# A change to a kernel

A Trainium2 kernel in raw Bass. Each change is traced through the code before it is run; then its result is given, and at the end why.

## The inputs

From the reference program:

~~~python
kernel_name = 'mk_gnn_ffn_d1_gnn_r8_4c4149'
~~~

The reference program's inputs, by name, type and shape:

~~~text
x: float32 [6250, 256]
src: int32 [100000]
dst: int32 [100000]
edge_weight1: float32 [100000, 1]
L0_gnn_mW1: float32 [513, 256]
L0_gnn_mb1: float32 [256]
L0_gnn_ln_g: float32 [256]
L0_gnn_ln_b: float32 [256]
L0_gnn_mW2: float32 [256, 256]
L0_gnn_mb2: float32 [256]
L0_gnn_uW1: float32 [512, 256]
L0_gnn_ub1: float32 [256]
L0_gnn_uW2: float32 [256, 256]
L0_gnn_ub2: float32 [256]
L0_ffn_router_w: float32 [8, 256]
L0_ffn_w1: float32 [8, 256, 256]
L0_ffn_b1: float32 [8, 256]
L0_ffn_w2: float32 [8, 256, 256]
L0_ffn_b2: float32 [8, 256]
~~~

## The kernel

This version passes the check below. Parts that the changes do not touch are left out, as marked.

~~~python
from contextlib import ExitStack
import concourse.bass as bass
from concourse import mybir
F32 = mybir.dt.float32
F32R = mybir.dt.float32r
BF16 = mybir.dt.bfloat16
I32 = mybir.dt.int32
U32 = mybir.dt.uint32
ALU = mybir.AluOpType
ACT = mybir.ActivationFunctionType
AX_X = mybir.AxisListType.X
ds = bass.ds
P = 128
D = 256
KC = D // P
# ... lines 16 to 31 left out
TILES = (EP * EC + (PIECE + 2 * (PACK - 1) + P - 1) * BINS) // P
GROUPS = -(-TILES // 2)
TILES = 2 * GROUPS
RING = 6
RUN = 3
LAND = 3
CHUNK = 2
CHUNKS = -(-GROUPS // CHUNK)
# ... lines 40 to 61 left out
def hold(engine, semaphore, value):
    engine.wait_ge(semaphore, value)
    engine.nop(nofuse=True)
# ... lines 65 to 68 left out
def gnn_ffn(nc, t, out):
    with ExitStack() as whole:
# ... lines 71 to 81 left out
        with ExitStack() as edges:
            kept = {
                "a_at": nc.sbuf_base,
                "a_hi": edges.enter_context(nc.sbuf_tensor("a_hi", [P, BINS, D], F32R)),
                "a_lo": edges.enter_context(nc.sbuf_tensor("a_lo", [P, BINS, D], F32R)),
                "slots": edges.enter_context(nc.sbuf_tensor("slots", [P, TILES + 2, 2], F32)),
                "w2_hi": edges.enter_context(nc.sbuf_tensor("w2_hi", [P, KC, D], F32R)),
                "w2_lo": edges.enter_context(nc.sbuf_tensor("w2_lo", [P, KC, D], F32R)),
                "iota": edges.enter_context(nc.sbuf_tensor("iota", [P, P], F32)),
                "node_no": edges.enter_context(nc.sbuf_tensor("node_no", [P, 8], F32)),
                "words_out": [edges.enter_context(nc.semaphore(f"words_out{b}")) for b in range(2)],
# ... lines 93 to 97 left out
        with ExitStack() as rest:
            def sb(name, shape, dt=F32):
                return rest.enter_context(nc.sbuf_tensor(name, shape, dt))
# ... lines 101 to 116 left out
def nodes_and_sort(nc, t, dram, node_rows, ident, kept):
    a_hi, a_lo, slots = kept["a_hi"], kept["a_lo"], kept["slots"]
    with ExitStack() as ctx:
        def sb(name, shape, dt=F32):
            return ctx.enter_context(nc.sbuf_tensor(name, shape, dt))
        used = []
        def sem(name):
            used.append(ctx.enter_context(nc.semaphore(name)))
            return used[-1]
        def psum(name):
            return ctx.enter_context(nc.psum_tensor(name, [P, 512], F32))
# ... lines 128 to 133 left out
        before = sb("before", [P, P])
# ... lines 135 to 192 left out
        size = early_sb("size", [P, BINS])
# ... lines 194 to 343 left out
        def _(sp):
            sp.wait_ge(pads_set, 3)
            for dst, name, landed in ((srci, "src", src_in), (dsti, "dst", dst_in), (wgt, "edge_weight1", wgt_in)):
                flat = t[name] if name != "edge_weight1" else t[name].rearrange("e o -> (e o)")
                for p0, p1 in ((0, 112), (112, EP - 1)):
                    sp.dma_start(dst[p0:p1, :], flat[p0 * EC:p1 * EC].rearrange("(p c) -> p c", c=EC)
                                 ).then_inc(landed, 16)
                sp.dma_start(dst[EP - 1:EP, 0:REAL], one_row(flat[(EP - 1) * EC:])).then_inc(landed, 16)
# ... lines 352 to 445 left out
        def _(act):
# ... lines 447 to 466 left out
            nc.scalar.activation(weight[:, 0:EC], wgt[:], ACT.Copy).then_inc(weights_placed, 1)
            for s, (p, k) in enumerate(stages):
# ... lines 469 to 474 left out
                nc.scalar.activation(pairs_of(weight_low, p, k), low, ACT.Copy).then_inc(low_saved, 1)
                act.wait_ge(lows_set, s + 1)
                nc.scalar.activation(sides(key[:], p, k)[1], pairs_of(key_max[:], p, k), ACT.Copy
# ... lines 478 to 480 left out
            nc.scalar.activation(by_word[:, :, :, 2].bitcast(F32R),
                                 weight[:, 0:PIECES * PIECE].rearrange("p (n e) -> p n e", e=PIECE), ACT.Copy
                                 ).then_inc(pay_part, 1)
            act.wait_ge(fields, 1)
            nc.scalar.activation(by_word[:, :, :, 1], row_int[:], ACT.Copy, bias=-1.0).then_inc(pay_ready, 1)
            act.wait_ge(fields, 2)
            nc.scalar.activation(by_word[:, :, :, 0], dst_int[:], ACT.Copy).then_inc(pay_ready, 1)
            act.wait_ge(pay_part, 1)
            nc.scalar.nop().then_inc(pay_ready, 1)
            def turned(i):
# ... lines 491 to 494 left out
                nc.scalar.activation(ht[:, k], ps_t[k].rearrange("p (c n) -> p c n", c=KC), ACT.Copy
                                     ).then_inc(ht_ready, 1)
            turned(0)
            for i in range(BINS):
# ... lines 499 to 501 left out
                nc.scalar.activation(a_hi[0:BIN, i, :], ps_a[i % 2][0:BIN, :], ACT.Copy).then_inc(a_hi_ready, 1)
            act.wait_ge(loose_in, 16)
            nc.scalar.activation(packed[:].rearrange("h (p e) w -> h p (e w)", e=PIECE - 1),
                                 loose[:, :, 1:PIECE, :].rearrange("h p e w -> h p (e w)"), ACT.Copy
                                 ).then_inc(loose_copied, 1)
            act.wait_ge(xh_part, BINS)
            nc.scalar.activation(node_rows[:].rearrange("p b f -> p (b f)"), zero[:].broadcast_to([P, BINS * XROW]),
                                 ACT.Copy)
            act.wait_ge(a_lo_ready, BINS)
            for b in range(1, BLOCKS, 2):
                n = min(P, TILES - b * P)
                act.wait_ge(by_tile_in[b], 16)
                nc.scalar.activation(words_by_tile[0:n, b],
                                     by_tile[0:n, b, :].rearrange("t (p w) -> t w p", w=WORDS)[:, 1:, :], ACT.Copy
                                     ).then_inc(words_odd, 1)
                act.wait_ge(by_tile_turned, b + 1)
                nc.scalar.activation(slots[:, b * P:b * P + n, :],
                                     ps_s[1][:, 0:2 * P].rearrange("p (w t) -> p t w", w=2)[:, 0:n, :], ACT.Copy
# ... lines 520 to 572 left out
        def _(dve):
# ... lines 574 to 777 left out
            nc.vector.tensor_copy(kept["w2_hi"][:], w2[:]).then_inc(w2_split, 1)
            dve.wait_ge(w2_split, 5)
            nc.vector.tensor_tensor(kept["w2_lo"][:], w2[:], kept["w2_hi"][:].bitcast(F32), ALU.subtract)
# ... lines 781 to 818 left out
            nc.vector.tensor_tensor(gap[:], pos[:], real_so_far[:], ALU.subtract).then_inc(packing, 1)
            dve.wait_ge(packing, 3)
            nc.vector.tensor_tensor(move[0][:], gap[:], real[:], ALU.mult).then_inc(packing, 1)
            dve.wait_ge(loose_copied, 1)
            d = 1
            step = 0
            while d < LOOSE:
                now, then = move[step % 2], move[1 - step % 2]
                done = 4 + 4 * step
                dve.wait_ge(packing, done)
                nc.vector.tensor_scalar(moves_now[:], now[:], step, 1, ALU.logical_shift_right, ALU.bitwise_and
                                        ).then_inc(packing, 1)
                dve.wait_ge(packing, done + 1)
                nc.vector.copy_predicated(
                    packed[:, 0:LOOSE - d, :],
                    moves_now[:, d:].rearrange("h (n o) -> h n o", o=1).broadcast_to([H, LOOSE - d, WORDS]),
                    packed[:, d:, :]).then_inc(packing, 1)
                nc.vector.scalar_tensor_tensor(out=then[:], in0=moves_now[:], scalar=0.0, in1=now[:],
                                               op0=ALU.is_equal, op1=ALU.mult).then_inc(packing, 1)
                dve.wait_ge(packing, done + 3)
                nc.vector.copy_predicated(then[:, 0:LOOSE - d], moves_now[:, d:], now[:, d:]).then_inc(packing, 1)
                d *= 2
                step += 1
            done = 4 + 4 * step
            nc.vector.tensor_scalar(beyond[:], pos[:], real_so_far[:, LOOSE - 1:LOOSE], None, ALU.is_gt
                                    ).then_inc(packing, 1)
            nc.vector.tensor_scalar(no_pack[:], pos[:].rearrange("h (n e) -> h n e", e=PACK)[:, :, 0],
                                    real_so_far[:, LOOSE - 1:LOOSE], None, ALU.is_gt).then_inc(packing, 1)
            dve.wait_ge(rests_spread, 3)
            nc.vector.tensor_scalar(pack_to[:], kept["iota"][0:H, 0:PACKS], pack_base[:, 0:1], None, ALU.add
                                    ).then_inc(packing, 1)
            dve.wait_ge(packing, done + 3)
            nc.vector.copy_predicated(packed[:, :, 1], beyond[:], none[:]).then_inc(packing, 1)
            dve.wait_ge(pack_consts, 3)
            nc.vector.copy_predicated(pack_to[:], no_pack[:], pack_far[:]).then_inc(packing, 1)
            dve.wait_ge(packing, done + 5)
            nc.vector.tensor_copy(pack_place[:], pack_to[:]).then_inc(pack_ready, 1)
            for b in range(0, BLOCKS, 2):
                n = min(P, TILES - b * P)
                dve.wait_ge(by_tile_in[b], 16)
                nc.vector.tensor_copy(words_by_tile[0:n, b],
                                      by_tile[0:n, b, :].rearrange("t (p w) -> t w p", w=WORDS)[:, 1:, :]
                                      ).then_inc(words_even, 1)
                dve.wait_ge(by_tile_turned, b + 1)
                nc.vector.tensor_copy(slots[:, b * P:b * P + n, :],
                                      ps_s[0][:, 0:2 * P].rearrange("p (w t) -> p t w", w=2)[:, 0:n, :]
                                      ).then_inc(slots_even, 1)
        return used
def messages(nc, dram, node_rows, ident, kept, used):
    a_hi, a_lo, slots, iota = kept["a_hi"], kept["a_lo"], kept["slots"], kept["iota"]
    w2_hi, w2_lo, node_no = kept["w2_hi"], kept["w2_lo"], kept["node_no"]
    with ExitStack() as ctx:
        def sb(name, shape, dt=F32):
            return ctx.enter_context(nc.sbuf_tensor(name, shape, dt))
        def sem(name):
            return ctx.enter_context(nc.semaphore(name))
        tile_bin = node_rows[BIN:BIN + 1].rearrange("p b f -> p (b f)")[:, 0:TABLE_P * TABLE_C].bitcast(I32)
        dst_row = sb("dst_row", [P, RING, 2], I32)
        st6 = sb("st6_m", [P, 2, 6])
        mv = sb("mv_m", [P, RING, 2, 2])
        rstd = sb("rstd_m", [P, RING, 2])
        moved = sb("moved", [P, RUN, 2])
        shift = sb("shift", [P, RING, 2])
        half = sb("half_m", [P, RUN, 2])
        onehot_t = sb("onehot_t", [P, HELD, CHUNK * 2 * P], F32R)
        landed = [sb(f"landed{r}", [P, 2, D]) for r in range(LAND)]
        rows = [sb(f"rows{r}", [P, 2, D]) for r in range(2)]
        t_hi = sb("t_hi", [P, 2, 2, KC, P], F32R)
        t_lo = sb("t_lo", [P, 2, 2, KC, P], F32R)
        msgs = [sb(f"msgs{r}", [P, 2, D]) for r in range(2)]
        rows += [sb(f"rows{r}", [P, 2, D]) for r in range(2, RING)]
        onehot = sb("onehot", [P, 3, 2, BIN])
        def psum(name, n=2, width=512):
            return [ctx.enter_context(nc.psum_tensor(f"{name}{k}", [P, width], F32)) for k in range(n)]
        ps_pre = psum("ps_pre")
        ps_rt = psum("ps_rt")
        ps_z = psum("ps_z")
        ps_agg = psum("ps_agg")
        table_in = sem("table_in")
        start = sem("start")
# ... lines 899 to 906 stand in the diff
        silu_ready = sem("silu_ready")
        tile_stats = sem("tile_stats")
        stats_ready = sem("stats_ready")
        eps_added = sem("eps_added")
        rstd_ready = sem("rstd_ready")
        mean_scaled = sem("mean_scaled")
        shift_ready = sem("shift_ready")
        norm_ready = sem("norm_ready")
        rows_turned = sem("rows_turned")
        hi_ready = sem("hi_ready")
        lo_ready = sem("lo_ready")
        z_ready = sem("z_ready")
        msg_ready = sem("msg_ready")
        part_ready = sem("part_ready")
        added = sem("added")
        block = ctx.enter_context(nc.Block())
        def pipeline(engine, step, last, turns=2):
            for n in range(2 * RING):
                step(n // RING, n % RING, lambda d: n - d >= 0)
            whole_turns = (GROUPS - 1) // (turns * RING) * turns
            with engine.Fori(2 // turns, whole_turns // turns) as j:
                for turn in range(turns):
                    for r in range(RING):
                        step(turns * j + turn if turns > 1 else j, r, lambda d: True)
            for n in range(whole_turns * RING, GROUPS + last):
                step(n // RING, n % RING, lambda d: n - d < GROUPS)
        def run_of(j, r, d):
            return RING // RUN * j + (r - d) // RUN, (r - d) % RING
        @block.sync
        def _(sp):
            sp.dma_start(tile_bin, one_row(dram["tile_bins"])).then_inc(table_in, 16)
            sp.wait_ge(kept["words_out"][0], 16)
            for c in range(CHUNKS):
                first = 2 * CHUNK * c
                last = min(first + 2 * CHUNK, TILES)
                if first < P <= last:
                    sp.wait_ge(kept["words_out"][1], 16 * (-(-TILES // P) - 1))
                if c >= HELD:
                    sp.wait_ge(a_gathered, CHUNK * (c - HELD + 1))
                size = (last - first) * P
                words = dram["tile_words"][:, first:last, :].rearrange("w t p -> w (t p)")
                sp.dma_start(onehot_t[0:BIN, c % HELD, 0:size].bitcast(F32), words[0:1, :].broadcast_to([BIN, size])
                             ).then_inc(words_in[c % HELD], 16)
                sp.dma_start(onehot_t[BIN:P, c % HELD, 0:size].bitcast(F32), words[1:3, :]
                             ).then_inc(words_in[c % HELD], 16)
            sp.wait_ge(table_in, 16)
        @block.gpsimd
        def _(pool):
            pool.sem_clear(range(used[0].num, used[-1].num + 1))
            nc.gpsimd.memset(half[:], -0.5).then_inc(start, 1)
            pool.wait_ge(start, 1)
            def step(j, r, live):
# ... lines 959 to 965 stand in the diff
                        nc.gpsimd.indirect_dma_start(
                            landed[r % LAND][:, i, :], None, dram["b_rows"],
                            bass.IndirectOffsetOnAxis(ap=dst_row[:, r, i:i + 1], axis=0)).then_inc(b_landed[r % LAND], 16)
                if live(5) and (r - 5) % RUN == 0:
                    m, s = run_of(j, r, 5)
                    ready = RUN * (m + 1)
                    hold(pool, stats_ready, min(ready, GROUPS) if isinstance(ready, int) else ready)
                    nc.gpsimd.tensor_scalar(mv[:, s:s + RUN, :, 1], mv[:, s:s + RUN, :, 1], 1.0, LN_EPS, ALU.mult,
                                            ALU.add).then_inc(eps_added, 1)
                    pool.wait_ge(eps_added, m + 1)
                    nc.gpsimd.tensor_tensor(rstd[:, s:s + RUN, :], mv[:, s:s + RUN, :, 1], half[:], ALU.pow
                                            ).then_inc(rstd_ready, 1)
            pipeline(pool, step, 5)
        @block.scalar
        def _(act):
            def place_rows(g, r, size):
                nc.scalar.activation(dst_row[:, r:r + size, :],
# ... lines 983 to 989 stand in the diff
                    size = min(RUN, GROUPS - n - RUN) if isinstance(n, int) else RUN
                    if size > 0:
                        place_rows(n + RUN, (r + RUN) % RING, size)
                if live(6):
                    g, q = n - 6, (r - 6) % RING
                    if (r - 6) % RUN == 0:
                        act.wait_ge(shift_ready, run_of(j, r, 6)[0] + 1)
                    for i in range(2):
                        nm = nc.scalar.activation(rows[q][:, i, :], rows[q][:, i, :], ACT.Identity,
                                                  bias=shift[:, q, i:i + 1], scale=rstd[:, q, i:i + 1])
                    nm.then_inc(norm_ready, 1)
                if live(8):
                    g, k = n - 8, (r - 8) % 2
                    act.wait_ge(z_ready, g + 1)
                    nc.scalar.activation(msgs[k][:], ps_z[k][:].rearrange("p (i n) -> p i n", i=2), ACT.Silu
                                         ).then_inc(msg_ready, 1)
                if live(6):
                    g, k = n - 6, (r - 6) % 2
                    if isinstance(n, int) and n == 6:
                        act.wait_ge(kept["words_out"][0], 16)
                        act.wait_ge(kept["words_out"][1], 16 * (-(-TILES // P) - 1))
                    act.wait_ge(rows_turned, g + 1)
                    if live(6 + 2) and not live(8):
                        act.wait_ge(z_ready, g - 1)
                    nc.scalar.activation(t_hi[:, k].rearrange("p i c e -> p (i c e)"), ps_rt[k][:], ACT.Copy
# ... lines 1015 to 1034 stand in the diff
                    b = [pe.value_load(tile_bin[0:1, ds(2 * (n - 1) + i, 1)], min_val=0, max_val=BINS - 1)
                         for i in range(2)]
                    g, k = n - 1, (r - 1) % 2
# ... lines 1038 to 1052 stand in the diff
                    pe.wait_ge(norm_ready, g + 1)
                    if live(6 + 2):
                        pe.wait_ge(lo_ready, g - 1)
                    for i in range(2):
                        for c in range(KC):
                            tr = pe.transpose(ps_rt[k][:, (i * KC + c) * P:(i * KC + c + 1) * P],
                                              rows[q][:, i, c * P:(c + 1) * P], ident[:])
                    tr.then_inc(rows_turned, 1)
                if live(9):
                    g, k, q = n - 9, (r - 9) % 2, (r - 9) % RING
                    pe.wait_ge(onehot_ready, g + 1)
                    pe.wait_ge(msg_ready, g + 1)
                    if live(9 + 2):
                        pe.wait_ge(added, 2 * (g - 1))
                    for i in range(2):
                        mm = pe.matmul(ps_agg[k][0:BIN, i * D:(i + 1) * D], onehot[:, q % 3, i, :], msgs[k][:, i, :],
                                       start=True, stop=True)
                    mm.then_inc(part_ready, 1)
                if live(7):
                    g, k = n - 7, (r - 7) % 2
                    pe.wait_ge(lo_ready, g + 1)
                    if live(7 + 2):
                        pe.wait_ge(msg_ready, g - 1)
                    for i in range(2):
                        z = ps_z[k][:, i * D:(i + 1) * D]
                        for c in range(KC):
                            pe.matmul(z, t_hi[:, k, i, c, :], w2_hi[:, c, :], start=(c == 0), stop=False)
                            pe.matmul(z, t_hi[:, k, i, c, :], w2_lo[:, c, :], start=False, stop=False)
                            mm = pe.matmul(z, t_lo[:, k, i, c, :], w2_hi[:, c, :], start=False, stop=(c == KC - 1))
                    mm.then_inc(z_ready, 1)
            pipeline(pe, step, 9)
        @block.vector
        def _(dve):
            dve.wait_ge(table_in, 16)
            bin_regs = [dve.alloc_register(f"bin{k}") for k in range(4)]
            bins = {}
            def step(j, r, live):
                n = RING * j + r
                b = [bins.get(2 * (r % 2) + i) for i in range(2)]
                def add_sums(i):
                    g = n - 10
                    dve.wait_ge(part_ready, g + 1)
                    if i or live(10 + 1):
                        dve.wait_ge(added, 2 * g + i)
                    sums = node_rows[0:BIN, ds(b[i], 1), 0:D]
                    nc.vector.tensor_tensor(sums, sums, ps_agg[r % 2][0:BIN, i * D:(i + 1) * D]
                                            .rearrange("p (o f) -> p o f", o=1), ALU.add).then_inc(added, 1)
                if live(6) and (r - 6) % RUN == 0:
                    m, s = run_of(j, r, 6)
                    dve.wait_ge(rstd_ready, m + 1)
                    nc.vector.tensor_tensor(moved[:], mv[:, s:s + RUN, :, 0], rstd[:, s:s + RUN, :], ALU.mult
                                            ).then_inc(mean_scaled, 1)
                if live(0) and r % CHUNK == 0:
                    held = r // CHUNK % HELD
                    size = 2 * P * (min(CHUNK, GROUPS - n) if isinstance(n, int) else CHUNK)
                    dve.wait_ge(words_in[held], 32 * (RING // CHUNK // HELD * j + r // (CHUNK * HELD) + 1))
                    rows_of = onehot_t[0:BIN, held, 0:size]
                    nc.vector.tensor_scalar(rows_of, rows_of.bitcast(F32), node_no[0:BIN, 0:1], None, ALU.is_equal
                                            ).then_inc(onehot_t_ready, 1)
                if live(6) and (r - 6) % RUN == 0:
                    m, s = run_of(j, r, 6)
                    dve.wait_ge(mean_scaled, m + 1)
                    nc.vector.tensor_scalar(shift[:, s:s + RUN, :], moved[:], -1.0, 1.0, ALU.mult, ALU.add
                                            ).then_inc(shift_ready, 1)
                if live(10):
                    if r % 2 == 0:
                        dve.load(bin_regs, tile_bin[0:1, ds(2 * (n - 10), 4)])
                        for k in range(4):
                            bins[k] = dve.snap(bin_regs[k], min_val=0, max_val=BINS - 1)
                        b = [bins[0], bins[1]]
                    add_sums(0)
                if live(7):
                    g, q = n - 7, (r - 7) % RING
                    if live(7 + 3):
                        dve.wait_ge(part_ready, g - 3 + 1)
                    nc.vector.tensor_tensor(
                        onehot[:, q % 3],
                        iota[:, 0:BIN].rearrange("p (o n) -> p o n", o=1).broadcast_to([P, 2, BIN]),
                        slots[:, ds(2 * g, 2), 1:2].broadcast_to([P, 2, BIN]), ALU.is_equal).then_inc(onehot_ready, 1)
                if live(10):
                    add_sums(1)
                if live(2):
                    g, q = n - 2, (r - 2) % RING
                    dve.wait_ge(silu_ready, g + 1)
                    if live(2 + 1):
                        dve.wait_ge(stats_ready, g)
                    for i in range(2):
                        nc.vector.bn_stats(st6[:, i, :], rows[q][:, i, :]).then_inc(tile_stats, 1)
                if live(7):
                    g, k = n - 7, (r - 7) % 2
                    dve.wait_ge(hi_ready, g + 1)
                    if live(2):
                        dve.wait_ge(tile_stats, 2 * (n - 2) + 2)
                    nc.vector.tensor_tensor(t_lo[:, k].rearrange("p i c e -> p (i c e)"), ps_rt[k][:],
                                            t_hi[:, k].rearrange("p i c e -> p (i c e)").bitcast(F32),
                                            ALU.subtract).then_inc(lo_ready, 1)
                if live(2):
                    g, q = n - 2, (r - 2) % RING
                    if not live(7):
                        dve.wait_ge(tile_stats, 2 * g + 2)
# ... lines 1153 to 1158 stand in the diff
    E = EXPERTS
    with ExitStack() as ctx:
        def sb(name, shape, dt=F32):
            return ctx.enter_context(nc.sbuf_tensor(f"{name}_up", shape, dt))
        def sem(name):
            return ctx.enter_context(nc.semaphore(name))
        def psum(name):
            return ctx.enter_context(nc.psum_tensor(name, [P, 512], F32))
        u1b = sb("u1b", [P, KC, D])
        u2 = sb("u2", [P, KC, D])
        rw = sb("rw", [P, KC, E])
        u_row = sb("u_row", [P, R, D])
        xh_row = sb("xh_row", [P, R, D])
        agg_t = sb("agg_t", [P, TURNED, KC, BIN])
        act1 = sb("act1", [P, R, D])
        act1_t = sb("act1_t", [P, TURNED, KC, BIN])
        x1 = sb("x1", [P, R, D])
        h2_t = sb("h2_t", [P, TURNED, KC, BIN])
        st6 = sb("st6_u", [P, R, 6])
        ids = sb("ids", [P, 2, BINS])
        mv, gain = spread["mv"], spread["gain"]
        rstd = sb("rstd_u", [P, BINS])
        half = sb("half_u", [P, 2])
        blank = sb("blank", [P, E, 2, XROW])
        logits = sb("logits", [P, BINS, E])
        pcol = sb("pcol", [P, 1])
        before = sb("before_u", [P, P])
        ones = sb("ones_u", [P, P])
        real = sb("real", [P, 1])
        index = sb("index", [P, BATCH, E])
        region = sb("region", [P, BATCH, E])
        left = sb("left", [P, BATCH, E])
        work = sb("work_r", [P, BATCH, E])
        low = sb("low", [P, BATCH])
        best = sb("best", [P, 2, BINS])
        prob = sb("prob", [P, BINS, E])
        total = sb("total", [P, BINS])
        both_p = sb("both_p", [P, BINS])
        hot = [[sb(f"hot{k}_{i}", [P, BATCH, E]) for k in range(2)] for i in range(2)]
        both = [sb(f"both{i}", [P, BATCH, E]) for i in range(2)]
        earlier = sb("earlier", [P, BINS + 1, E])
        place_f = sb("place_f", [P, 2, BATCH])
        place = sb("place", [P, 2, BINS], I32)
        tri = sb("tri", [1, E, E])
        tile_k = sb("tile_k", [1, MOE_TILES, E])
        tile_256k = sb("tile_256k", [1, MOE_TILES])
        n_i = sb("n_i", [1, E], I32)
        n_f = sb("n_f", [1, E])
        gap = sb("gap", [1, E])
        upto = sb("upto", [1, E])
        tri_w = sb("tri_w", [1, E, E])
        row_f = sb("row_f", [1, MOE_TILES])
        tail = sb("tail", [1, E], I32)
        ps_at, ps_st, ps_ht, ps_v, ps_l, ps_r = (psum(f"ps_{x}") for x in ("at", "st", "ht", "v", "l", "r"))
        ps_y = [psum("ps_y0"), psum("ps_y1")]
        weights_in = sem("weights_in")
        biases_in = sem("biases_in")
        u_in = [sem(f"u_in{r}") for r in range(R)]
        xh_in = [sem(f"xh_in{r}") for r in range(R)]
        agg_turned = sem("agg_turned")
        agg_t_ready = sem("agg_t_ready")
        v_ready = sem("v_ready")
        v_added = sem("v_added")
        silu_ready = sem("silu_ready")
        act_turned = sem("act_turned")
        act_t_ready = sem("act_t_ready")
        y_ready = sem("y_ready")
        x1_ready = sem("x1_ready")
        stats_part = sem("stats_part")
        stats_ready = sem("stats_ready")
        eps_added = sem("eps_added")
        consts = sem("consts_u")
        masks = sem("masks_u")
        rstd_ready = sem("rstd_ready")
        h2_ready = sem("h2_ready")
        sum_ready = sem("sum_ready")
        h2_turned = sem("h2_turned")
        h2_t_ready = sem("h2_t_ready")
        l_ready = sem("l_ready")
        l_kept = sem("l_kept")
# ... lines 1239 to 1265 left out
        def landed(b, n):
# ... lines 1267 to 1310 left out
        def _(pool):
# ... lines 1312 to 1332 left out
            def normal(g):
                hold(pool, stats_ready, g + 2)
# ... lines 1335 to 1344 left out
            def send_second(b, i):
                if i == 0:
                    hold(pool, second_named, b + 1)
                send(BATCHES[b][0] + i, 1, second_landed)
            for n in range(STEPS):
# ... lines 1350 to 1360 left out
                for b, (s, size) in enumerate(BATCHES):
# ... lines 1362 to 1364 left out
                    if i == 0:
                        pool.wait_ge(first_named, 1)
                        hold(pool, placed, b + 1)
# ... lines 1368 to 1375 left out
            for b in (len(BATCHES) - 2, len(BATCHES) - 1):
                pool.wait_ge(first_landed[b % 2], landed(b, 2))
            pool.wait_ge(second_landed, 16 * BINS)
        @block.scalar
        def _(act):
            for n in range(STEPS):
                g = n - 9
                if due(g):
                    act.wait_ge(l_ready, g + 1)
                    nc.scalar.activation(logits[0:BIN, g, :], ps_l[0:BIN, 0:E], ACT.Copy).then_inc(l_kept, 1)
                g = n - 1
                if due(g):
# ... lines 1388 to 1390 left out
                    nc.scalar.activation(agg_t[:, g % TURNED], turned_view(ps_at), ACT.Copy).then_inc(agg_t_ready, 1)
                g = n - 4
                if due(g):
# ... lines 1394 to 1396 left out
                    nc.scalar.activation(act1_t[:, g % TURNED], turned_view(ps_st), ACT.Copy).then_inc(act_t_ready, 1)
                g = n - 8
                if due(g):
# ... lines 1400 to 1402 left out
                    nc.scalar.activation(h2_t[:, g % TURNED], turned_view(ps_ht), ACT.Copy).then_inc(h2_t_ready, 1)
                g = n - 2
                if due(g):
                    act.wait_ge(v_added, g + 1)
                    nc.scalar.activation(act1[0:BIN, g % R, :], act1[0:BIN, g % R, :], ACT.Silu
                                         ).then_inc(silu_ready, 1)
                if n == 8:
                    act.wait_ge(consts, 12)
                    nc.scalar.activation(node_rows[0:BIN, :, D:D + 1].bitcast(I32),
                                         ids[0:BIN, 0, :].rearrange("p (b o) -> p b o", o=1), ACT.Copy
                                         ).then_inc(first_named, 1)
                b = batch_at(n, SEND + BATCH)
                if b is not None:
                    s, size = BATCHES[b]
                    act.wait_ge(first_landed[b % 2], landed(b, 2))
                    nc.scalar.activation(node_rows[0:BIN, s:s + size, D:D + 1].bitcast(I32),
                                         ids[0:BIN, 1, s:s + size].rearrange("p (b o) -> p b o", o=1), ACT.Copy
                                         ).then_inc(second_named, 1)
                i = weight_at(n)
                if i is not None:
                    if i == 0:
                        act.wait_ge(w["in"], 16 * 2)
                    nc.scalar.activation(w["hi"][i % 2][:, i // 2], w["raw"][i % 2][:, i // 2], ACT.Copy
# ... lines 1426 to 1431 left out
        def _(pe):
            pe.wait_ge(weights_in, 16 * 4)
            def turn(ps, rows):
                for c in range(KC):
                    tr = pe.transpose(ps[:, c * BIN:(c + 1) * BIN], rows[:, c * P:(c + 1) * P], ident[0:BIN, 0:BIN])
# ... lines 1437 to 1441 left out
            for n in range(STEPS):
# ... lines 1443 to 1449 left out
                if due(g):
                    pe.wait_ge(silu_ready, g + 1)
# ... lines 1452 to 1491 left out
        def _(dve):
# ... lines 1493 to 1499 left out
            def pick(b, k):
                s, size = BATCHES[b]
                rows = logits[0:BIN, s:s + size, :] if k == 0 else left[0:BIN, 0:size, :]
# ... lines 1503 to 1506 left out
                then(nc.vector.tensor_reduce(top, rows, AX_X, ALU.max))
                then(nc.vector.tensor_tensor(a, rows, top.rearrange("p (b o) -> p b o", o=1)
# ... lines 1509 to 1513 left out
                if k == 0:
                    then(nc.vector.scalar_tensor_tensor(out=left[0:BIN, 0:size, :], in0=h, scalar=-FAR, in1=rows,
# ... lines 1516 to 1546 left out
            for n in range(STEPS):
# ... lines 1548 to 1567 left out
                if due(g):
                    q = g % R
                    dve.wait_ge(stats_part, g + 1)
                    hold(dve, stats_part, g + 1)
# ... lines 1572 to 1624 left out
            rows, top, p = logits[0:BIN], best[0:BIN, 0, :], prob[0:BIN]
            nc.vector.tensor_tensor(p, rows, top.rearrange("p (b o) -> p b o", o=1).broadcast_to([BIN, BINS, E]),
# ... lines 1627 to 1643 left out
def experts(nc, dram, node_rows, ident, w, shares, spread, tile_e, tile_off, out):
    E = EXPERTS
    T = MOE_TILES
    X, Y, R, F = 8, 4, 4, 8
    w_hi, w_lo = w["hi"], w["lo"]
    with ExitStack() as ctx:
        def sb(name, shape, dt=F32):
            return ctx.enter_context(nc.sbuf_tensor(name, shape, dt))
        def sem(name):
            return ctx.enter_context(nc.semaphore(name))
# ... lines 1654 to 1663 left out
        def psum(name):
            return [ctx.enter_context(nc.psum_tensor(f"{name}{k}", [P, 512], F32)) for k in range(2)]
# ... lines 1666 to 1685 left out
        def rows(n):
# ... lines 1687 to 1692 left out
        def _(sp):
# ... lines 1694 to 1702 left out
            for n in range(BINS):
# ... lines 1704 to 1706 left out
                sp.dma_start(y_back[0:rows(n), n % F, :, :], both[n, 0:rows(n)]).then_inc(y_in[n % F], 16)
        @block.gpsimd
        def _(pool):
            for k in range(T):
                hold(pool, y_kept, k + 1)
# ... lines 1712 to 1716 left out
        def _(act):
            for n in range(T + 4):
                if due(n):
# ... lines 1720 to 1722 left out
                    nc.scalar.activation(w1_hi[:, n % 2].rearrange("p c n -> p (c n)"),
                                         w_hi[0][:, ds(e, 1)].rearrange("p o c n -> p (o c n)"), ACT.Copy
# ... lines 1725 to 1728 left out
                    nc.scalar.activation(x_hi[:, n % 2].rearrange("p c n -> p (c n)"), ps_x[n % 2][:], ACT.Copy
                                         ).then_inc(x_hi_ready, 1)
                k = n - 3
                if due(k):
# ... lines 1733 to 1735 left out
                    nc.scalar.activation(g_hi[:, k % R], g[:, k % R], ACT.Copy).then_inc(g_hi_ready, 1)
# ... lines 1737 to 1750 left out
            for n in range(BINS):
                act.wait_ge(second_added, n + 1)
                act.dma_start(out[n * BIN:n * BIN + rows(n), :], node_rows[0:rows(n), n, 0:D]).then_inc(stored, 16)
            act.wait_ge(stored, 16 * BINS)
        @block.tensor
        def _(pe):
            e_of = {}
            for n in range(T + 5):
# ... lines 1759 to 1768 left out
                if due(k):
# ... lines 1770 to 1773 left out
                    for i in range(2):
                        to = ps_y[k % 2][:, i * D:(i + 1) * D]
                        rows = slice(i * P, (i + 1) * P)
                        for q in range(KC):
                            for a, b in ((g_hi, w_hi), (g_hi, w_lo), (g_lo, w_hi)):
                                mm = pe.matmul(to, a[:, k % R, q, rows],
# ... lines 1780 to 1802 left out
        def _(dve):
# ... lines 1804 to 1834 left out
            for n in range(BINS + 1):
                if n < BINS:
                    m = rows(n)
# ... lines 1838 to 1842 left out
                if last >= 0:
                    m = rows(last)
# ... lines 1845 to 1864 left out
~~~

## The check

Each version is built for the chip and then run in the instruction-level simulator with its race detector on. The run must end, and the outputs must be finite and agree with the reference within bounds. A version can fail by a data race, a semaphore race, a deadlock, NaN or inf, wrong values, a read of memory that it has not written, or a refusal by the build. The simulator fills memory that was never written with NaN and refuses most reads of bytes that still belong to an earlier tile.

## Change 1, to the kernel above

~~~diff
--- before.py
+++ after.py
@@ -899,8 +899,7 @@
         dst_ready = sem("dst_ready")
         b_landed = [sem(f"b_landed{r}") for r in range(LAND)]
         words_in = [sem(f"words_in{b}") for b in range(HELD)]
-        bits_set = sem("bits_set")
-        seeded = sem("seeded")
+        pre_ready = sem("pre_ready")
         onehot_ready = sem("onehot_ready")
         onehot_t_ready = sem("onehot_t_ready")
         a_gathered = sem("a_gathered")
@@ -959,7 +958,7 @@
                 n = RING * j + r
                 if live(0):
                     if live(LAND):
-                        hold(pool, seeded, n - LAND + 1)
+                        hold(pool, pre_ready, n - LAND + 1)
                     if r % RUN == 0:
                         hold(pool, dst_ready, run_of(j, r, 0)[0] + 1)
                     for i in range(2):
@@ -983,7 +982,6 @@
                                      slots[:, ds(2 * g, 2 * size), 0].rearrange("p (g i) -> p g i", i=2), ACT.Copy
                                      ).then_inc(dst_ready, 1)
             place_rows(0, 0, RUN)
-            act.wait_ge(bits_set, 2)
             def step(j, r, live):
                 n = RING * j + r
                 if r % RUN == 0:
@@ -1015,20 +1013,12 @@
                                          ).then_inc(hi_ready, 1)
                 if live(1):
                     g, q = n - 1, (r - 1) % RING
-                    act.wait_ge(a_gathered, g + 1)
-                    nc.scalar.activation(rows[q][:].rearrange("p i f -> p (i f)"), ps_pre[q % 2][:], ACT.Silu
-                                         ).then_inc(silu_ready, 1)
-                if live(0):
-                    act.wait_ge(b_landed[r % LAND], 32 * (RING // LAND * j + r // LAND + 1))
-                    nc.scalar.activation(ps_pre[r % 2][:], landed[r % LAND][:].rearrange("p i f -> p (i f)"), ACT.Copy
-                                         ).then_inc(seeded, 1)
+                    act.wait_ge(pre_ready, g + 1)
+                    nc.scalar.activation(rows[q][:], rows[q][:], ACT.Silu).then_inc(silu_ready, 1)
             pipeline(act, step, 8)
         @block.tensor
         def _(pe):
             pe.wait_ge(table_in, 16)
-            for k in range(2):
-                pe.matmul(ps_pre[k][:], w2_hi[:, 0, 0:P], w2_hi[:].rearrange("p c n -> p (c n)"), start=True, stop=True
-                          ).then_inc(bits_set, 1)
             def step(j, r, live):
                 n = RING * j + r
                 if live(1):
@@ -1038,15 +1028,16 @@
                     at = (r - 1) % RING
                     if at % CHUNK == 0:
                         pe.wait_ge(onehot_t_ready, RING // CHUNK * j + (r - 1) // CHUNK + 1)
-                    pe.wait_ge(seeded, g + 1)
+                    if live(1 + 2):
+                        pe.wait_ge(pre_ready, g - 1)
                     for i in range(2):
                         pre = ps_pre[k][:, i * D:(i + 1) * D]
                         e = (at % CHUNK * 2 + i) * P
                         hot = onehot_t[:, at // CHUNK % HELD, e:e + P]
                         pe.matmul(pre, hot, a_hi[:, ds(b[i], 1), :].rearrange("p o f -> p (o f)"),
-                                  start=False, stop=False, skip_group_check=True)
+                                  start=True, stop=False)
                         mm = pe.matmul(pre, hot, a_lo[:, ds(b[i], 1), :].rearrange("p o f -> p (o f)"),
-                                       start=False, stop=True, skip_group_check=True)
+                                       start=False, stop=True)
                     mm.then_inc(a_gathered, 1)
                 if live(6):
                     g, k, q = n - 6, (r - 6) % 2, (r - 6) % RING
@@ -1153,6 +1144,15 @@
                     for i in range(2):
                         ag = nc.vector.bn_aggr(mv[:, q, i, :], st6[:, i, :])
                     ag.then_inc(stats_ready, 1)
+                if live(1):
+                    g, q = n - 1, (r - 1) % RING
+                    dve.wait_ge(a_gathered, g + 1)
+                    if live(RING + 1):
+                        dve.wait_ge(rows_turned, g - RING + 1)
+                    dve.wait_ge(b_landed[q % LAND], 32 * (RING // LAND * j + (r - 1) // LAND + 1))
+                    nc.vector.tensor_tensor(rows[q][:].rearrange("p i f -> p (i f)"),
+                                            landed[q % LAND][:].rearrange("p i f -> p (i f)"), ps_pre[q % 2][:],
+                                            ALU.add).then_inc(pre_ready, 1)
             pipeline(dve, step, 10, turns=2)
 def update(nc, t, dram, node_rows, ident, w, shares, spread, tile_e, tile_off):
     R, TURNED = 4, 2
~~~

### Trace

1. The hunks in order.
   - Semaphores: `bits_set` and `seeded` go and `pre_ready` arrives.
   - Pool: the guard before the gather into `landed[r % LAND]` changes from `seeded` to `pre_ready`, with the same number.
   - ACT prologue: `act.wait_ge(bits_set, 2)` goes.
   - ACT step: the wait on `b_landed`, the Copy into `ps_pre`, and Silu from `ps_pre` go. Silu now runs in place on `rows[q]` after `pre_ready`.
   - PE prologue: two matmuls that set bits in `ps_pre` go.
   - PE step: `seeded` is replaced by `pre_ready >= g - 1`, and the flags become `start=True` then `start=False`.
   - DVE step: a new last block adds `landed` and `ps_pre` into `rows[q]`, after `a_gathered`, `rows_turned` and `b_landed`.

2. PSUM flags. Per half `i`, the order is hi with `start=True, stop=False`, then lo with `start=False, stop=True`. The second half's start clears the written bits of the whole 2 KiB bank. The Trainium skill's PSUM page says that only bits are cleared, not data, and half 0 is already complete by then. Half 1's hi then sets its own columns and its lo adds to them. The old bit-setting matmuls are no longer needed, so the sums are right.

3. Reuse of the `ps_pre` banks. Could PE write bank `k` while DVE still reads it? Group g and group g-2 share a bank. The wait `pre_ready, g - 1` means that groups 0 to g-2 are added. At n=3, g=2, it waits for 1, which is group 0. Before that, `live(1 + 2)` is false and the banks are fresh. In the tail, `live(1)` implies `live(3)`. In the other direction, DVE waits for `a_gathered >= g + 1`, which is attached to the last matmul. Closed.

4. Operands and indices of the new add. One input is in SBUF and one in PSUM, and the output is in SBUF fp32; the PSUM page allows one PSUM tensor input. All three views are [128, 512]. For r=0, j=2: n=12, g=11, q=5, `q % LAND` = 2 = 11 % 3, and `q % 2` = 1 = 11 % 2. The `b_landed` threshold is 32*(4 + (-1) + 1) = 128. Slot 2 has served groups 2, 5, 8 and 11, four pairs of 32, so 128 agrees.

5. Reuse of `landed`. Pool at step n waits for `pre_ready >= n - 2`, so group n-3 has been added. At n=3 the wait is for 1, which is group 0. The next pair on the same `b_landed` semaphore is issued only after DVE has passed its wait for the previous 32, so that wait cannot be met by later increments.

6. Reuse of `rows[q]`. The new write for group g follows `rows_turned >= g - 5`, which covers group g-6. The transposes of g-6 followed `norm_ready`, and so followed ACT's normalisation. `live(RING + 1)` first holds at n=7, g=6, waiting for 1. ACT's in-place Silu waits for `pre_ready >= g + 1`, and `bn_stats` waits for `silu_ready`. For the first use, the write is behind `a_gathered`, as the old Silu write was. Nothing is open here.

7. Could the engines wait in a ring? DVE step n ends on `a_gathered` for group n-1, from PE step n's first block. That block needs `onehot_t_ready` from DVE step n-1 or earlier and `pre_ready` for group n-3 from DVE step n-2. PE step n-1 needs `norm_ready` for n-7 (ACT step n-1), `msg_ready` for n-10 (ACT step n-2) and `lo_ready` for n-8 (DVE step n-1). ACT step n-1 needs `pre_ready` for n-2, from DVE step n-1's end, and `shift_ready` from DVE step n-1. Pool step n-1 issues its gather before its statistics wait, and its gather needs group n-4 added. Every edge points backwards, so there is no cycle.

8. The removed ACT wait on `b_landed`: what else did it order? ACT also writes `dst_row`, the index buffer of the gathers: `nc.scalar.activation(dst_row[:, r:r + size, :], ...)`. It is called at `r % RUN == 0` as `place_rows(n + RUN, (r + RUN) % RING, size)`. `dst_row` has `RING` = 6 slots. At step n the call fills slots for groups n+3, n+4, n+5, the same slots that groups n-3, n-2, n-1 used. The reader is Pool's `indirect_dma_start` with `ap=dst_row[:, r, i:i + 1]`.

9. Does the old order cover this? In the old step n-1, ACT's last block waited for `b_landed` of group n-1. By the start of step n, both gathers of groups n-3 to n-1 had landed, so their indices had been read. That one wait protected `dst_row` as well as `landed`.

10. The new order at the first reuse, n=3. ACT has been through these waits:
    - step 0: none in `live(1)`;
    - step 1: `pre_ready >= 1` (group 0);
    - step 2: `pre_ready >= 2` (group 1).
    
    At step 3, `r % RUN == 0` holds and `place_rows(6, 0, 3)` writes slots 0, 1 and 2. Slot 2 holds the indices of group 2. Group 2's add needs ACT to be ordered behind `pre_ready >= 3`, which ACT waits for only later, in step 3's last block.

11. Does any other line order group 2's gather before that write? `place_rows` has no wait, and between `if r % RUN == 0:` and the call there is only the `size` line. Pool's `dst_ready` wait orders ACT before Pool, not the reverse. Pool issues group 2's gather after `dst_ready >= 1` alone, since `live(3)` is false at n=2. DVE's second increment of `pre_ready` depends on `b_landed[1]`, not on `b_landed[2]`. Thus neither completion nor even issue of group 2's gather is ordered before ACT's write. The DMA page of the Trainium skill gives the completion semaphore as the ordering available, and ACT has not observed it.

12. A middle trip, n=12. ACT refills slots 3, 4 and 5 for groups 15 to 17. Its latest `pre_ready` wait was for 11, groups up to 10. Slot 5 belongs to group 11, whose gather is ordered only by `b_landed[2] >= 128`, seen by DVE in step 12's end. ACT's other waits, `z_ready`, `rows_turned` and `shift_ready`, concern groups 3 to 6 or so and say nothing of gather 11. Slots 3 and 4 (groups 9 and 10) are covered. The same single slot is exposed at every refill. In the last trips the refill stops when `size` is not positive, but many exposed refills come before.

13. Weighing. The PSUM flags, the new add, the `landed` and `rows` reuse and the wait graph close. The uncovered access is ACT's write of `dst_row` slot (n-1) % 6 against the gather of group n-1 that reads it, first at n=3. The missing ordering is present on every schedule. If ACT came early, wrong rows might also be gathered, but the race detector should report the unordered pair first. The forecast is a data race on `dst_row`.

Verdict before the run: it fails with a data race (chance of passing: 6 in 100).

### Result

The version failed with a data race.

~~~text
RaceCondition: Single-core race (core 0)
WRITE(dst_row) without proper synchronization with prior op READ(dst_row) that updates b_landed2 to 16, but this WRITE only waited on b_landed2 >= 0.
Prior Instruction I-4751 :  PL DMACopy out=[dt.float32@landed2_set:[[512, 128], [1, 256]]] in=[dt.float32@b_rows_set:[[256, 6300], [1, 256]], dt.int32@dst_row_set+4:[[12, 128], [1, 1]], R[Pool_last_index_4749]] queue=qPoolDynamic mode=Copy oob_is_err=True cce_op=AluOpType.bypass single_packet=False ant_dge_precooked=False  update:S[b_landed2]+=16
Current Instruction I-5156 : ACT Activation out=[dt.int32@dst_row_set:[[12, 128], [1, 6]]] in=[dt.float32@slots_set+24:[[1680, 128], [2, 6]], 0, 1, 0] func=ActivationFunctionType.Copy  update:S[dst_ready]++1
~~~

## Trying a fix

Steps 8 to 11 found it: I-4751 reads `dst_row_set+4` (slot 2, group 2) and raises `b_landed2`; I-5156 is ACT's refill from `slots_set+24`, group 6. The refill at step n must follow group n-1's gather. Waiting for `pre_ready >= n` supplies that through DVE's landing wait.

~~~diff
--- before.py
+++ after.py
@@ -988,4 +988,6 @@
                     size = min(RUN, GROUPS - n - RUN) if isinstance(n, int) else RUN
                     if size > 0:
+                        if live(RUN):
+                            act.wait_ge(pre_ready, n)
                         place_rows(n + RUN, (r + RUN) % RING, size)
                 if live(6):
~~~

The n-th `pre_ready` increment follows DVE's wait for both gathers of group n-1, so all three refilled slots have been read. The new risk is a deadlock. DVE step n needs ACT only through step n-1, PE's first block of step n likewise, and the gather of group n-1 uses indices placed at step n-6 when n divides by 3. Every edge points backwards. A hidden second fault is the remaining risk, and a small one. Chance of passing: 90 in 100.

The patched version passed the check.

The run confirms the `dst_row` order in the simulator; the patched version was not run on a chip, and no hunk was tested alone. The patch cures the fault with more order than needed: the refill needs only the landing of group n-1's gathers, but it now also follows that group's matmuls and add, and so do ACT's normalisation and message Silu at those steps. In the forecast, "placed at step n-6" fails at n = 3, where `place_rows(0, 0, RUN)` placed them. "All three refilled slots" and the need to follow group n-1's gather do not hold at the last refill, which writes two slots.

## Why change 1 failed

The deciding rule, from the skill's DMA page, is that a DMA's completion semaphore orders it, so an engine that then writes what the DMA reads must be ordered behind that completion, directly or through another engine. Before the change, ACT's last block of step 2 waited for the group 2 gathers itself, ahead of the refill. The code gives the chip no other order, so the gather may read new indices there too (not run).

The trace in hindsight. Steps 8 to 12 decided it; step 10 names the reported pair. The counts recheck: the `b_landed` threshold is 128 at n = 12, and the refill of slots 3 to 5 leaves slot 5 exposed. There are two slips, both without effect. Step 11 says "there is only the `size` line" before the call, but `if size > 0:` stands there too, and neither is a wait. Step 12 says that the slot is exposed "at every refill", but a refill with `size` below `RUN` does not write its third slot. The message's 1680 elements per partition of `slots` give 838 tiles and 419 groups, so the last refill, at n = 414, has size 2 and leaves group 413's slot alone. The patched version keeps the PSUM flags, the DVE add and the `landed` and `rows` guards unchanged, so its pass supports steps 2 to 6 in the simulator. For step 7 it shows that the wait graph does not deadlock with one more ACT wait in it. The runs named no second fault.

To carry over. When a DMA completion wait moves from one engine to another, list every buffer that the DMA reads, index buffers included, and that the old engine, or an engine ordered behind it, later writes, and every buffer that the DMA writes and that they later read or write. Then check, from the first reuse on, that some order, direct or through another engine, puts each such access behind the completion of every earlier DMA that used those bytes and conflicts with it.
